# Finale of the graph-attention kernel: the next batch's mean computation is moved ahead on the Vector engine, the Scalar engine's order is changed, and node_max gets two slots

A Trainium2 kernel in raw Bass, reviewed for correctness before it was run.

## The reference

~~~python
import numpy as np
import jax
import jax.numpy as jnp
def _softmax(x, axis=-1):
    return jax.nn.softmax(x, axis=axis)
def _gelu(x):
    return jax.nn.gelu(x, approximate=True)
def _silu(x):
    return jax.nn.silu(x)
def _sigmoid(x):
    return jax.nn.sigmoid(x)
def _layernorm(x, axis=-1, eps=1e-05):
    m = jnp.mean(x, axis=axis, keepdims=True)
    v = jnp.var(x, axis=axis, keepdims=True)
    return (x - m) / jnp.sqrt(v + eps)
def _scatter_add(tgt, idx, src, axis=0):
    return tgt.at[idx].add(src)
def _segment_sum(src, seg, n):
    return jax.ops.segment_sum(src, seg, n)
kernel_name = 'mk_gnn_preln_d1_gnn_r8_a548f8'
def setup_inputs(seed: int=0):
    np.random.seed(seed)
    _w = jnp.asarray
    def _rec_inputs():
        import jax
        import jax.numpy as jnp
        _gk = jax.random.key(seed)
        x = -0.0002117 + 1 * jax.random.normal(jax.random.fold_in(_gk, 1), (6250, 256), jnp.float32)
        _s = jax.random.randint(jax.random.fold_in(_gk, 2), (100000,), 0, 6250, jnp.int32)
        _d = jax.random.randint(jax.random.fold_in(_gk, 3), (100000,), 0, 6250, jnp.int32)
        _loop = jnp.arange(6250, dtype=jnp.int32)
        src = jnp.concatenate([_s, _d, _loop])
        dst = jnp.concatenate([_d, _s, _loop])
        _o = jnp.argsort(dst, stable=True)
        src = src[_o]
        dst = dst[_o]
        edge_attr_32 = jax.random.uniform(jax.random.fold_in(_gk, 12), (206250, 32), jnp.float32, 0.0, 1)
        return (x, src, dst, edge_attr_32)
    x, src, dst, edge_attr_32 = _rec_inputs()
    def _L0_gnn_setup():
        import jax, jax.numpy as jnp
        import numpy as np
        N = 12500
        E = 200000
        D_NODE = 256
        D_MSG = 128
        D_RBF = 32
        H = 8
        D_HEAD = D_MSG // H
        key = jax.random.key(seed)
        ks = jax.random.split(key, 12)
        x = jax.random.normal(ks[0], (N, D_NODE), dtype=jnp.float32)
        rbf = jax.random.uniform(ks[1], (E, D_RBF), dtype=jnp.float32)
        dst = jax.random.randint(ks[2], (E,), 0, N)
        r = jax.random.randint(ks[3], (E,), 1, N)
        src = (dst + r) % N
        edge_index = jnp.stack([src, dst]).astype(jnp.int64)
        batch = jnp.zeros((N,), dtype=jnp.int64)
        s = 0.05
        W_n2m = jax.random.normal(ks[4], (D_MSG, D_NODE), dtype=jnp.float32) * s
        W_r2m = jax.random.normal(ks[5], (D_MSG, D_RBF), dtype=jnp.float32) * s
        Wl = jax.random.normal(ks[6], (D_MSG, D_MSG), dtype=jnp.float32) * s
        bl = jnp.zeros((D_MSG,), dtype=jnp.float32)
        Wr = jax.random.normal(ks[7], (D_MSG, D_MSG), dtype=jnp.float32) * s
        br = jnp.zeros((D_MSG,), dtype=jnp.float32)
        We = jax.random.normal(ks[8], (D_MSG, D_MSG), dtype=jnp.float32) * s
        att = jax.random.normal(ks[9], (H, D_HEAD), dtype=jnp.float32) * s
        bias = jnp.zeros((D_MSG,), dtype=jnp.float32)
        W_m2n = jax.random.normal(ks[10], (D_NODE, D_MSG), dtype=jnp.float32) * s
        return {'x': x, 'rbf': rbf, 'edge_index': edge_index, 'batch': batch, 'W_n2m': W_n2m, 'W_r2m': W_r2m, 'Wl': Wl, 'bl': bl, 'Wr': Wr, 'br': br, 'We': We, 'att': att, 'bias': bias, 'W_m2n': W_m2n}
    _L0_gnn_all = _L0_gnn_setup()
    _L0_gnn_in = {k: v for k, v in _L0_gnn_all.items() if k in ('W_n2m', 'W_r2m', 'Wl', 'bl', 'Wr', 'br', 'We', 'att', 'bias', 'W_m2n')}
    del _L0_gnn_all
    return {'x': x, 'src': src, 'dst': dst, 'edge_attr_32': edge_attr_32, 'L0_gnn_W_n2m': _L0_gnn_in['W_n2m'], 'L0_gnn_W_r2m': _L0_gnn_in['W_r2m'], 'L0_gnn_Wl': _L0_gnn_in['Wl'], 'L0_gnn_bl': _L0_gnn_in['bl'], 'L0_gnn_Wr': _L0_gnn_in['Wr'], 'L0_gnn_br': _L0_gnn_in['br'], 'L0_gnn_We': _L0_gnn_in['We'], 'L0_gnn_att': _L0_gnn_in['att'], 'L0_gnn_bias': _L0_gnn_in['bias'], 'L0_gnn_W_m2n': _L0_gnn_in['W_m2n']}
def reference(x, src, dst, edge_attr_32, L0_gnn_W_n2m, L0_gnn_W_r2m, L0_gnn_Wl, L0_gnn_bl, L0_gnn_Wr, L0_gnn_br, L0_gnn_We, L0_gnn_att, L0_gnn_bias, L0_gnn_W_m2n):
    import jax
    import jax.numpy as jnp
    def _L0_gnn_ref(x, rbf, edge_index, batch, W_n2m, W_r2m, Wl, bl, Wr, br, We, att, bias, W_m2n):
        import jax, jax.numpy as jnp
        import numpy as np
        N = 12500
        E = 200000
        D_NODE = 256
        D_MSG = 128
        D_RBF = 32
        H = 8
        D_HEAD = D_MSG // H
        n = x.shape[0]
        h, d = att.shape
        xm = x @ W_n2m.T
        ea = rbf @ W_r2m.T
        src, dst = (edge_index[0], edge_index[1])
        deg = jax.ops.segment_sum(jnp.ones((ea.shape[0],), ea.dtype), dst, num_segments=n)
        loop_attr = jax.ops.segment_sum(ea, dst, num_segments=n) / jnp.maximum(deg, 1.0)[:, None]
        loop_idx = jnp.arange(n, dtype=src.dtype)
        src_f = jnp.concatenate([src, loop_idx])
        dst_f = jnp.concatenate([dst, loop_idx])
        ea_f = jnp.concatenate([ea, loop_attr], axis=0)
        xl = (xm @ Wl.T + bl).reshape(n, h, d)
        xr = (xm @ Wr.T + br).reshape(n, h, d)
        e = (ea_f @ We.T).reshape(-1, h, d)
        u = jax.nn.leaky_relu(xl[src_f] + xr[dst_f] + e, 0.2)
        logits = jnp.einsum('ehd,hd->eh', u, att)
        mx = jax.ops.segment_max(logits, dst_f, num_segments=n)
        p = jnp.exp(logits - mx[dst_f])
        denom = jax.ops.segment_sum(p, dst_f, num_segments=n)
        alpha = p / denom[dst_f]
        msg = xl[src_f] * alpha[:, :, None]
        out = jax.ops.segment_sum(msg, dst_f, num_segments=n).reshape(n, h * d) + bias
        return out @ W_m2n.T
    edge_index = jnp.stack([src, dst])
    batch0 = jnp.zeros((6250,), jnp.int32)
    h = jnp.maximum(_layernorm(x, axis=-1), 0.0)
    x = x + _L0_gnn_ref(h, edge_attr_32, edge_index, batch0, L0_gnn_W_n2m, L0_gnn_W_r2m, L0_gnn_Wl, L0_gnn_bl, L0_gnn_Wr, L0_gnn_br, L0_gnn_We, L0_gnn_att, L0_gnn_bias, L0_gnn_W_m2n)
    return x
_drawn_inputs = setup_inputs
def setup_inputs(seed=0):
    import zlib
    import numpy as np
    out = dict(_drawn_inputs(seed))
    spreads = {'L0_gnn_bl': (0.0, 0.1), 'L0_gnn_br': (0.0, 0.8), 'L0_gnn_bias': (0.0, 0.1)}
    factors = {'edge_attr_32': 8.0,
     'L0_gnn_W_r2m': 8.0,
     'L0_gnn_Wr': 8.0,
     'L0_gnn_We': 8.0,
     'L0_gnn_att': 8.0}
    for name, (base, spread) in spreads.items():
        noise = np.random.default_rng([zlib.crc32(name.encode()), seed]).standard_normal(out[name].shape)
        drawn = base * np.exp(spread * noise) if base else spread * noise
        out[name] = jnp.asarray(drawn.astype(out[name].dtype))
    for name, factor in factors.items():
        out[name] = (out[name] * factor).astype(out[name].dtype)
    return out
~~~

## The kernel before

This version passed the check below.

Parts that the change does not touch are left out, as marked.

~~~python
from contextlib import ExitStack
import numpy as np
import concourse.bass as bass
from concourse import mybir
FP32, BF16, I32 = mybir.dt.float32, mybir.dt.bfloat16, mybir.dt.int32
ALU, ACT, AX = mybir.AluOpType, mybir.ActivationFunctionType, mybir.AxisListType
P = 128
N, D_NODE, D_MSG, D_RBF, HEADS = 6250, 256, 128, 32, 8
D_HEAD = D_MSG // HEADS
E = 206250
TILES = 4
GROUP = TILES * P
SPLIT = 2
PIECE = GROUP // SPLIT
PT = TILES // SPLIT
PIECES = -(-E // PIECE)
OVERLAP = PIECES * PIECE - E
WINDOWS = -(-N // P)
LAST_ROWS = N - (WINDOWS - 1) * P
STEPS = -(-(PIECES + WINDOWS - 1) // SPLIT)
PARTS = 3
HC = D_HEAD + 2
MSG = HEADS * HC
CNT = MSG + 1
AGG = CNT + D_RBF
BIG = 2.0 ** 100
FAR = -2.0 ** 99
NO_NODE = 1 << 20
NO_ROW = WINDOWS * P
EPS = 1e-5
SLOPE = 0.2
RING = 24
SRING = 8
MRING = 3
UNROLL = 48
BATCH = 8
BATCHES = -(-STEPS // BATCH)
MASK_ROWS = BATCHES * BATCH
WALK = SPLIT * MASK_ROWS
META_ROWS = WALK - (WINDOWS - 1)
CHUNKS = -(-MASK_ROWS // P)
LAG = BATCH + 9
ROWS = BATCH * HEADS
SEQ = 2 * SPLIT * BATCH + 1
MASK = PIECE + 1
FIRST = MASK
LAST = FIRST + PIECE
MASKS = LAST + PIECE + 3
XCHUNKS = 6
WRING = 4
FB = 7
FBATCH = WINDOWS // FB
assert FB * FBATCH == WINDOWS
def sweep(eng, start, lo, hi, end, ring, unroll):
    rounds = (hi - lo) // unroll
# ... lines 56 to 64 left out
def one(k):
    return slice(k, k + 1) if isinstance(k, int) else bass.DynSlice(k, 1)
def entries(nc, engine, tab, k, top):
    at_k = slice(SPLIT * k, SPLIT * k + SPLIT) if isinstance(k, int) else bass.DynSlice(SPLIT * k, SPLIT)
    _, values = nc.values_load_multi_w_load_instructions(
        tab[0:1, at_k], engines=[engine], min_val=0, max_val=top,
        skip_runtime_bounds_check_because="the prologue counts the walk's windows and edges within these bounds")
    return values
# ... lines 73 to 82 left out
def gat_kernel(nc, x, src, dst, edge_attr, W_n2m, W_r2m, Wl, bl, Wr, br, We, att, bias, W_m2n, out):
    xl_table = nc.dram_tensor("xl_table", (WINDOWS * P + 1, D_MSG), FP32, kind="Internal").ap()
    meta_dram = nc.dram_tensor("meta_dram", (META_ROWS, 3, PIECE), I32, kind="Internal").ap()
    slot_dram = nc.dram_tensor("slot_dram", (MASK_ROWS, GROUP), BF16, kind="Internal").ap()
    masks_dram = nc.dram_tensor("masks_dram", (WALK, MASKS), BF16, kind="Internal").ap()
    with ExitStack() as ctx:
        def sb(name, shape, dt=FP32):
            return ctx.enter_context(nc.sbuf_tensor(name, shape, dt))
# ... lines 91 to 106 left out
        banks = ctx.enter_context(nc.psum_tensor("banks", [P, 8, 512], FP32))
# ... lines 108 to 116 left out
def prologue(nc, banks, xl_table, meta_dram, slot_dram, masks_dram, inputs,
# ... lines 118 to 124 left out
    with ExitStack() as ctx:
        def sb(name, shape, dt=FP32):
            return ctx.enter_context(nc.sbuf_tensor(name, shape, dt))
        def sem(name):
            return ctx.enter_context(nc.semaphore(name))
# ... lines 130 to 300 left out
        def _(act):
# ... lines 302 to 338 left out
            for w, s, _ in sweep(act, -2, WRING, WINDOWS - 2, WINDOWS, WRING, WRING):
                if inside(w + 2, WINDOWS):
                    if inside(w, WINDOWS):
                        act.wait_ge(hT_done, w + 1)
                    nc.scalar.activation(h[:, s % 2], at(x_sb, w + 2), ACT.Relu, bias=shift[:, one(w + 2)],
                                         scale=rstd[:, one(w + 2)]).then_inc(h_ready, 1)
                if inside(w + 1, WINDOWS):
                    act.wait_ge(hT_done, w + 2)
# ... lines 347 to 415 left out
        def _(dve):
# ... lines 417 to 453 left out
            dve.wait_ge(col_ready, 2)
            nc.vector.tensor_tensor(piece_col[:], entry_col[:], win_col[:], ALU.subtract).then_inc(piece_ready, 2)
            nc.vector.tensor_scalar(plus_base[:], win_col[:], float(P), None, ALU.mult).then_inc(base_ready, 1)
            nc.vector.tensor_scalar(minus_base[:], win_col[:], -float(P), None, ALU.mult).then_inc(base_ready, 1)
# ... lines 458 to 461 left out
            nc.vector.tensor_copy(win_tab[:], walk[0:1, 0]).then_inc(tabs_ready, 1)
            nc.vector.tensor_tensor(walk[0:1, 1], iota_s[0:1, :], walk[0:1, 0], ALU.subtract).then_inc(walk_done, 1)
            dve.wait_ge(walk_done, 3)
            nc.vector.tensor_scalar(edge_tab[:], walk[0:1, 1], float(PIECE), float(E - PIECE), ALU.mult, ALU.min
# ... lines 466 to 483 left out
            def masks_of(to, of, n):
# ... lines 485 to 489 left out
                dve.wait_ge(runs_ready, n)
                nc.vector.tensor_scalar(start, start, -BIG, None, ALU.mult).then_inc(starts_ready, 1)
                dve.wait_ge(starts_ready, n)
                inner, back = start[:, 1:PIECE], start[:, PIECE - 1:0:-1]
# ... lines 494 to 531 left out
            for w, s, r in sweep(dve, 0, WRING, WINDOWS - 2, WINDOWS + 2, WRING, WRING):
# ... lines 533 to 539 left out
                if inside(w - 1, WINDOWS):
                    dve.wait_ge(hi_ready, w)
                    nc.vector.tensor_tensor(rest[:, (s - 1) % WRING], lr_sb[:, (s - 1) % WRING, D_MSG:],
                                            parts_of(xr_parts, w - 1, 0), ALU.subtract).then_inc(rest_ready, 1)
                if inside(w - 2, WINDOWS):
                    dve.wait_ge(mid_ready, w - 1)
                    nc.vector.tensor_tensor(parts_of(xr_parts, w - 2, 2), rest[:, (s - 2) % WRING],
                                            parts_of(xr_parts, w - 2, 1), ALU.subtract).then_inc(lo_ready, 1)
def edge_loop(nc, banks, xl_table, slot_dram, masks_dram, edge_attr,
              xr_parts, ident, ident16, ones, iota_n, node_of, att_pad, Wc2, minus_slot, src_tab, win_tab, edge_tab,
              acc):
    with ExitStack() as ctx:
        def sb(name, shape, dt=FP32):
            return ctx.enter_context(nc.sbuf_tensor(name, shape, dt))
        def sem(name):
            return ctx.enter_context(nc.semaphore(name))
# ... lines 556 to 592 left out
        FULL, GATHERED = SPLIT * 16, TILES * 16
# ... lines 594 to 603 left out
        SET_UP, ACC_PARTS = 4, 7
        TICK, Z = 3, 5
        first, last_turn = -2, STEPS + LAG + 1
        looped = (4 * BATCH - 1, STEPS - 2)
        FORTH, BACK, ENDS, CHAIN, SPREAD, RAISE, TURN, SCALE, RESCALE = 1, 2, 3, 4, 5, 6, 7, 8, 9
# ... lines 609 to 617 left out
        def _(sp):
            for k, s, r in sweep(sp, 0, 4 * BATCH, STEPS, MASK_ROWS, UNROLL, UNROLL):
                if inside(k, STEPS):
# ... lines 621 to 626 left out
                    if inside(k - SRING, STEPS):
                        sp.wait_ge(ohT_ready, k - SRING + 1)
                    sp.dma_start(slot_bc[:, s % SRING], slot_dram[one(k)].broadcast_to([P, GROUP])
                                 ).then_inc(slots_in[s % SRING], 16)
                b, at_m = r * (UNROLL // BATCH) + s // BATCH, s // BATCH % MRING
                if s % BATCH == 0 and inside(b - MRING, BATCHES):
                    sp.wait_ge(last_ready, b - MRING + 1)
                for h in range(SPLIT):
                    at_row = h * ROWS + s % BATCH * HEADS
                    sp.dma_start(masks[at_row:at_row + HEADS, at_m],
                                 masks_dram[one(SPLIT * k + h)].broadcast_to([HEADS, MASKS])).then_inc(masks_in[at_m], 16)
        @block.gpsimd
        def _(pool):
# ... lines 640 to 740 left out
        def _(act):
            for k, s, r in sweep(act, first, *looped, last_turn, UNROLL, UNROLL):
# ... lines 743 to 747 left out
                if has(b):
                    act.wait_ge(spread_done, b + 1)
                    if inside(b - 1, BATCHES):
                        act.wait_ge(node_saved, 2 * b)
                        node = last_node[:, ((s - SCALE) // BATCH - 2) % 3]
                        nc.scalar.activation(factor[:], factor_ps, ACT.Identity, bias=node[:, 1:2], scale=node[:, 0:1]
                                             ).then_inc(factor_ready, 1)
                    else:
                        nc.scalar.activation(factor[:], factor_ps, ACT.Copy).then_inc(factor_ready, 1)
                m = s - LAG + 1
                if inside(k - LAG + 1, STEPS):
# ... lines 759 to 764 left out
                    if inside(k - LAG - 1, STEPS):
                        act.wait_ge(agg_done, TICK * (k - LAG))
                    nc.scalar.activation(onehot[:, m % 2], distance[:], ACT.Relu, scale=-1.0, bias=1.0
                                         ).then_inc(oh_ready, TICK)
                if inside(k, STEPS):
                    for h in range(SPLIT):
                        act.wait_ge(z_done, Z * k + (2, Z)[h])
                        if inside(k - 1, STEPS):
                            act.wait_ge(u_ready, Z * (k - 1) + (2, Z)[h])
                        nc.scalar.activation(relu[:, h], z_ps[h], ACT.Relu, scale=1.0 - SLOPE).then_inc(relu_ready, 2 + h)
                if inside(k + 1, STEPS):
                    act.wait_ge(rbfT_done, k + 2)
# ... lines 777 to 794 left out
        def _(dve):
            nc.vector.memset(msg[:, :, :, MSG:CNT], 1.0).then_inc(set_up, 1)
            nc.vector.memset(seq_max[:], -BIG).then_inc(set_up, 1)
            nc.vector.memset(seq_cut[:], -BIG).then_inc(set_up, 1)
            nc.vector.memset(seq_in[:], -BIG).then_inc(set_up, 1)
            dve.wait_ge(set_up, SET_UP)
            for k, s, r in sweep(dve, first, *looped, last_turn, UNROLL, UNROLL):
# ... lines 802 to 808 left out
                    if inside(k - 2, STEPS):
                        dve.wait_ge(z_done, Z * (k - 1))
                    if (s + 2) % BATCH == 3:
                        b = r * (UNROLL // BATCH) + (s + 2) // BATCH
                        if inside(b - 1, BATCHES):
                            dve.wait_ge(node_saved, 2 * b)
                    nc.vector.tensor_scalar(onehotT[:, n], slot_bc[:, q], node_of[:], None, ALU.is_equal
                                            ).then_inc(ohT_ready, 1)
                    if (s + 2) % BATCH == BATCH - 1:
                        b = r * (UNROLL // BATCH) + (s + 2) // BATCH
                        dve.wait_ge(ohT_ready, k + 3)
                        if inside(b - 3, BATCHES):
                            dve.wait_ge(factor_ready, b - 1)
                        node, column = last_node[:, (s + 2) // BATCH % 3], onehotT[:, n, GROUP - 1:GROUP]
                        nc.vector.tensor_copy(node[:, 0:1], column).then_inc(node_saved, 1)
                        nc.vector.tensor_scalar(node[:, 1:2], column, -1.0, 1.0, ALU.mult, ALU.add
                                                ).then_inc(node_saved, 1)
                if inside(a, STEPS):
                    w_sum = entries(nc, mybir.EngineType.DVE, win_tab, a, WINDOWS - 1)
                if inside(a, STEPS):
                    if isinstance(a, int) and a == 0:
                        dve.wait_ge(acc_zero, ACC_PARTS)
                    if (s - LAG - 1) % BATCH == 0:
                        b = r * (UNROLL // BATCH) + (s - LAG - 1) // BATCH
                        if inside(b - 1, BATCHES):
                            dve.wait_ge(rescaled, b)
                    for h in range(SPLIT):
                        dve.wait_ge(agg_done, TICK * a + (1, TICK)[h])
                        if inside(a - 1, STEPS) or h:
                            dve.wait_ge(added, TICK * a + h)
                        nc.vector.tensor_tensor(at(acc, w_sum[h]), at(acc, w_sum[h]), U_ps[h], ALU.add
                                                ).then_inc(added, 1 + h)
                m = s - LAG + 1
                if inside(k - LAG + 1, STEPS):
                    row = slice(m % BATCH * HEADS, (m % BATCH + 1) * HEADS)
                    if m % BATCH == 0:
                        b = r * (UNROLL // BATCH) + (s - LAG + 1) // BATCH
                        dve.wait_ge(wT_done, b + 1)
                    if inside(k - LAG - 1, STEPS):
                        dve.wait_ge(agg_done, TICK * (k - LAG))
                    to = msg[:, m % 2, :, 0:MSG].rearrange("p t (h c) -> p t h c", c=HC)
                    nc.vector.tensor_tensor(to[:, :, :, 0:D_HEAD],
                                            xl_g[:, m % RING].rearrange("p t (h d) -> p t h d", d=D_HEAD),
                                            w_ps[:, :, row].unsqueeze(3).broadcast_to([P, TILES, HEADS, D_HEAD]),
                                            ALU.mult).then_inc(msg_ready, TICK - 1)
                    nc.vector.tensor_copy(to[:, :, :, D_HEAD:HC], wm_ps[:, :, row]).then_inc(msg_ready, 1)
                if inside(k, STEPS):
                    for h in range(SPLIT):
                        dve.wait_ge(relu_ready, Z * k + (2, Z)[h])
                        if h == 0 and inside(k - 2, STEPS):
                            dve.wait_ge(L_done, k - 1)
                        nc.vector.scalar_tensor_tensor(out=uT[:, s % 2, h * PIECE:(h + 1) * PIECE], in0=z_ps[h],
                                                       scalar=SLOPE, in1=relu[:, h], op0=ALU.mult, op1=ALU.add
                                                       ).then_inc(u_ready, 2 + h)
                b = batch_at(s, r, FORTH)
                if has(b):
                    par, at_m = (s - FORTH) // BATCH % 2 ^ 1, ((s - FORTH) // BATCH - 1) % MRING
                    rounds = r * (UNROLL // BATCH // MRING) + ((s - FORTH) // BATCH - 1) // MRING + 1
                    dve.wait_ge(L_done, min(b * BATCH + BATCH, STEPS) if isinstance(b, int) else b * BATCH + BATCH)
                    dve.wait_ge(masks_in[at_m], rounds * BATCH * SPLIT * 16)
                    nc.vector.tensor_tensor_scan(forth[:], masks[:, at_m, 0:PIECE], LT_ps[par], -BIG, ALU.add, ALU.max
                                                 ).then_inc(forth_done, 1)
                b = batch_at(s, r, BACK)
                if has(b):
                    at_m = ((s - BACK) // BATCH - 1) % MRING
                    dve.wait_ge(forth_done, b + 1)
                    nc.vector.tensor_tensor_scan(run_max[:, ::-1], masks[:, at_m, PIECE:0:-1], forth[:, ::-1], -BIG,
                                                 ALU.add, ALU.max).then_inc(run_done, 1)
                b = batch_at(s, r, CHAIN)
                if has(b):
                    par = (s - CHAIN) // BATCH % 2 ^ 1
                    found, old, new = by_head(seq_in[:]), by_head(seq_max[:, 1 - par]), by_head(seq_max[:, par])
                    nc.vector.tensor_copy(found[:, :, 0:1], old[:, :, SEQ - 1:SEQ]).then_inc(seq_ready, 1)
                    dve.wait_ge(seq_ready, 3 * b + 3)
                    nc.vector.tensor_tensor_scan(seq_forth[:], seq_cut[:, 0:HEADS * SEQ], seq_in[:], -BIG, ALU.add,
                                                 ALU.max).then_inc(seq_half, 1)
                    dve.wait_ge(seq_half, b + 1)
                    nc.vector.tensor_tensor_scan(seq_max[:, par, ::-1], seq_cut[:, HEADS * SEQ:0:-1],
                                                 seq_forth[:, ::-1], -BIG, ALU.add, ALU.max).then_inc(seq_done, 1)
                    dve.wait_ge(seq_done, b + 1)
                    for e in (0, 1):
                        nc.vector.tensor_copy(end_row[:, e].rearrange("o (h k d) -> o d k h", h=SPLIT, k=BATCH),
                                              new[:, :, 1 + e:SEQ:2].rearrange("o d (k h) -> o d k h", h=SPLIT)
                                              ).then_inc(ends_listed, 1)
                    nc.vector.tensor_tensor(fall[:], old[:, :, SEQ - 1], new[:, :, 0], ALU.subtract
                                            ).then_inc(fall_ready, 1)
                b = batch_at(s, r, RAISE)
                if has(b):
                    par, at_m = (s - RAISE) // BATCH % 2 ^ 1, ((s - RAISE) // BATCH - 1) % MRING
                    dve.wait_ge(ends_ready, b + 1)
                    nc.vector.scalar_tensor_tensor(out=forth[:], in0=masks[:, at_m, FIRST:FIRST + PIECE],
                                                   scalar=ends[:, 0:1], in1=run_max[:], op0=ALU.add, op1=ALU.max
                                                   ).then_inc(firsts_raised, 1)
                    dve.wait_ge(firsts_raised, b + 1)
                    nc.vector.scalar_tensor_tensor(out=run_max[:], in0=masks[:, at_m, LAST:LAST + PIECE],
                                                   scalar=ends[:, 1:2], in1=forth[:], op0=ALU.add, op1=ALU.max
                                                   ).then_inc(run_ready, 1)
                    dve.wait_ge(run_ready, b + 1)
                    nc.vector.tensor_tensor(low[:], LT_ps[par], run_max[:], ALU.subtract).then_inc(below_ready, 1)
                    nc.vector.scalar_tensor_tensor(out=last_max[:], in0=masks[:, at_m, 1:MASK], scalar=-1.0 / BIG,
                                                   in1=run_max[:], op0=ALU.mult, op1=ALU.mult).then_inc(last_ready, 1)
                b = batch_at(s, r, RESCALE)
                if has(b) and inside(b - 1, BATCHES):
                    dve.wait_ge(factor_ready, b + 1)
                    dve.wait_ge(added, TICK * (a + 1))
                    last = acc[:, one(w_sum[SPLIT - 1]), 0:MSG].rearrange("p a (h c) -> p (a h) c", c=HC)
                    nc.vector.tensor_tensor(last, last, factor[:].unsqueeze(2).broadcast_to([P, HEADS, HC]), ALU.mult
                                            ).then_inc(rescaled, 1)
def finale(nc, banks, x, xl_table, xr_parts, ident, ident16, att_bc, Wc, W_outT, bias_col, acc, out):
    with ExitStack() as ctx:
        def sb(name, shape, dt=FP32):
            return ctx.enter_context(nc.sbuf_tensor(name, shape, dt))
        def sem(name):
            return ctx.enter_context(nc.semaphore(name))
        x_in = sb("x_in", [P, 2, FB, D_NODE])
        xl_in = sb("xl_in", [P, 2, FB, D_MSG])
        deg = sb("deg", [P, FB])
        inv_deg = sb("inv_deg", [P, FB])
        mean = sb("mean", [P, FB, D_RBF])
        meanT = sb("meanT", [P, FB, P])
        missing = sb("missing", [P, FB])
        node_max = sb("node_max", [P, FB, HEADS])
        z = sb("z_loop", [P, FB, D_MSG])
        relu_z = sb("relu_z", [P, FB, D_MSG])
        u = sb("u_loop", [P, FB, D_MSG])
        u_att = sb("u_att_loop", [P, FB, D_MSG])
        loop_logit = sb("loop_logit", [P, FB, HEADS])
        top = sb("top", [P, FB, HEADS])
        falls = sb("falls", [P, 2, FB, HEADS])
        weights = sb("weights", [P, 2, FB, HEADS])
        total_old = sb("total_old", [P, FB, HEADS])
        total = sb("total", [P, FB, HEADS])
        inv_total = sb("inv_total", [P, FB, HEADS])
        shares = sb("shares", [P, 2, FB, HEADS])
        old = sb("old", [P, 2, FB, D_MSG])
        own = sb("own", [P, 2, FB, D_MSG])
        gatT = sb("gatT", [P, FB, P])
        result = sb("result", [P, 2, FB, D_NODE])
        (deg_done, missing_done, inv_done, node_max_done, mean_done, meanT_done, meanT_ready, z_done, z_added, relu_done,
         u_done, att_done, logit_done, top_done, falls_done, weights_done, told_done, total_done, itotal_done,
         shares_done, old_done, own_done, gatT_done, gatT_ready, y_done, result_ready, tail_loaded, meanT_zero) = map(sem, (
             "deg_done", "missing_done", "inv_done", "node_max_done", "mean_done", "meanT_done", "meanT_ready",
             "zl_done", "z_added", "relul_done", "ul_done", "attl_done", "logitl_done", "top_done", "falls_done", "weights_done",
             "told_done", "total_done", "itotal_done", "shares_done", "old_done", "own_done", "gatT_done",
             "gatT_ready", "y_done", "result_ready", "tail_loaded", "meanT_zero"))
        xl_loaded, x_loaded = ([sem(f"{name}_loaded{i}") for i in (0, 1)] for name in ("xl", "x"))
        written = [sem(f"written{i}") for i in (0, 1)]
        block = ctx.enter_context(nc.Block())
        T_ps = banks[:, 0:2].rearrange("p b (w d) -> p (b w) d", d=P)
        z_ps = banks[:, 2:4].rearrange("p b (w d) -> p (b w) d", d=D_MSG)
        y_ps = banks[:, 4:8].rearrange("p b (w d) -> p (b w) d", d=D_NODE)
        halves = ((0, 4), (4, FB))
        @block.sync
        def _(sp):
            def rows(table, b, n=FB):
                return table[b * (FB * P):b * (FB * P) + n * P, :].rearrange("(w p) d -> p w d", p=P)
            def load_x(b):
                whole = FB if b < FBATCH - 1 else FB - 1
                sp.dma_start(x_in[:, b % 2, 0:whole], rows(x, b, whole)).then_inc(x_loaded[b % 2], 16)
                if b == FBATCH - 1:
                    sp.dma_start(x_in[0:LAST_ROWS, b % 2, FB - 1], x[N - LAST_ROWS:N, :]).then_inc(tail_loaded, 16)
            for b in (0, 1):
                sp.dma_start(xl_in[:, b], rows(xl_table, b)).then_inc(xl_loaded[b], 16)
            for b in (0, 1):
                load_x(b)
            for b in range(FBATCH):
                if b + 2 < FBATCH:
                    sp.wait_ge(own_done, b + 1)
                    sp.dma_start(xl_in[:, b % 2], rows(xl_table, b + 2)).then_inc(xl_loaded[b % 2], 16)
                sp.wait_ge(result_ready, 2 * (b + 1))
                whole = FB if b < FBATCH - 1 else FB - 1
                sp.dma_start(rows(out, b, whole), result[:, b % 2, 0:whole]).then_inc(written[b % 2], 16)
                if b + 2 < FBATCH:
                    load_x(b + 2)
            sp.dma_start(out[N - LAST_ROWS:N, :], result[0:LAST_ROWS, (FBATCH - 1) % 2, FB - 1]
                         ).then_inc(written[(FBATCH - 1) % 2], 16)
            for i in (0, 1):
                sp.wait_ge(written[i], 16 * (len(range(i, FBATCH, 2)) + (i == (FBATCH - 1) % 2)))
        @block.gpsimd
        def _(pool):
            nc.gpsimd.memset(meanT[:], 0.0).then_inc(meanT_zero, 1)
        @block.tensor
        def _(pe):
            for b in range(-1, FBATCH):
                n = b + 1
                if n < FBATCH:
                    pe.wait_ge(mean_done, n + 1)
                    if b >= 1:
                        pe.wait_ge(gatT_ready, b)
                    for i in range(FB):
                        mm = nc.tensor.transpose(T_ps[0:D_RBF, i], mean[:, i], ident[:])
                    mm.then_inc(meanT_done, 1)
                    if n:
                        pe.wait_ge(z_added, n)
                    for lo, hi in halves:
                        for part in range(PARTS):
                            nc.tensor.matmul(z_ps[:, lo:hi], ident16[:], xr_parts[:, n * FB + lo:n * FB + hi, part],
                                             start=part == 0, stop=False)
                    pe.wait_ge(meanT_ready, n + 1)
                    for i in range(FB):
                        mm = nc.tensor.matmul(z_ps[:, i], meanT[:, i], Wc[:], start=False, stop=i + 1 in (4, FB))
                    mm.then_inc(z_done, 1)
                if b >= 0:
                    pe.wait_ge(old_done, b + 1)
                    pe.wait_ge(own_done, b + 1)
                    pe.wait_ge(meanT_ready, min(n + 1, FBATCH))
                    for i in range(FB):
                        nc.tensor.matmul(T_ps[:, i], old[:, b % 2, i], ident[:], start=True, stop=False)
                        mm = nc.tensor.matmul(T_ps[:, i], own[:, b % 2, i], ident[:], start=False, stop=True)
                    mm.then_inc(gatT_done, 1)
                    pe.wait_ge(gatT_ready, b + 1)
                    if b:
                        pe.wait_ge(result_ready, 2 * b)
                    for lo, hi in halves:
                        for i in range(lo, hi):
                            mm = nc.tensor.matmul(y_ps[:, i], gatT[:, i], W_outT[:], start=True, stop=True)
                        mm.then_inc(y_done, 1)
        @block.scalar
        def _(act):
            for b in range(-1, FBATCH):
                n = b + 1
                if n < FBATCH:
                    act.wait_ge(meanT_done, n + 1)
                    if n == 0:
                        act.wait_ge(meanT_zero, 1)
                    nc.scalar.activation(meanT[0:D_RBF], T_ps[0:D_RBF, 0:FB], ACT.Copy).then_inc(meanT_ready, 1)
                if b >= 0:
                    act.wait_ge(gatT_done, b + 1)
                    if b:
                        act.wait_ge(y_done, 2 * b)
                    nc.scalar.activation(gatT[:], T_ps[:, 0:FB], ACT.Identity, bias=bias_col[:]).then_inc(gatT_ready, 1)
                if n < FBATCH:
                    act.wait_ge(z_added, n + 1)
                    if n:
                        act.wait_ge(u_done, n)
                    nc.scalar.activation(relu_z[:], z[:], ACT.Relu, scale=1.0 - SLOPE).then_inc(relu_done, 1)
                if n < FBATCH:
                    act.wait_ge(falls_done, 2 * n + 2)
                    nc.scalar.activation(weights[:], falls[:], ACT.Exp).then_inc(weights_done, 1)
        @block.vector
        def _(dve):
            def heads(ap):
                return ap.rearrange("p w (h d) -> p w h d", h=HEADS)
            def spread(ap):
                return ap.unsqueeze(3).broadcast_to([P, FB, HEADS, D_HEAD])
            def of(b):
                return acc[:, b * FB:(b + 1) * FB]
            def sums_of(b):
                return of(b)[:, :, 0:MSG].rearrange("p w (h c) -> p w h c", c=HC)
            def means(n):
                if n:
                    dve.wait_ge(meanT_done, n)
                nc.vector.tensor_scalar(deg[:], of(n)[:, :, MSG], 1.0, None, ALU.max).then_inc(deg_done, 1)
                nc.vector.tensor_scalar(missing[:], of(n)[:, :, MSG], 1.0, -1.0, ALU.min, ALU.add
                                        ).then_inc(missing_done, 1)
                dve.wait_ge(deg_done, n + 1)
                nc.vector.reciprocal(inv_deg[:], deg[:]).then_inc(inv_done, 1)
                dve.wait_ge(inv_done, n + 1)
                nc.vector.tensor_tensor(mean[:], of(n)[:, :, CNT:AGG],
                                        inv_deg[:].unsqueeze(2).broadcast_to([P, FB, D_RBF]), ALU.mult
                                        ).then_inc(mean_done, 1)
                dve.wait_ge(missing_done, n + 1)
                nc.vector.scalar_tensor_tensor(
                    out=node_max[:], in0=missing[:].unsqueeze(2).broadcast_to([P, FB, HEADS]), scalar=BIG,
                    in1=sums_of(n)[:, :, :, HC - 1], op0=ALU.mult, op1=ALU.add).then_inc(node_max_done, 1)
            def results(b):
                for half, (lo, hi) in enumerate(halves):
                    dve.wait_ge(y_done, 2 * b + half + 1)
                    if half == 0:
                        dve.wait_ge(x_loaded[b % 2], (b // 2 + 1) * 16)
                        if b >= 2:
                            dve.wait_ge(written[b % 2], (b // 2) * 16)
                    if half and b == FBATCH - 1:
                        dve.wait_ge(tail_loaded, 16)
                    nc.vector.tensor_tensor(result[:, b % 2, lo:hi], y_ps[:, lo:hi], x_in[:, b % 2, lo:hi], ALU.add
                                            ).then_inc(result_ready, 1)
            for b in range(-1, FBATCH):
                n = b + 1
                if n < FBATCH:
                    means(n)
                if b >= 0:
                    dve.wait_ge(weights_done, b + 1)
                    nc.vector.tensor_tensor(total_old[:], sums_of(b)[:, :, :, D_HEAD], weights[:, 0], ALU.mult
                                            ).then_inc(told_done, 1)
                    dve.wait_ge(told_done, b + 1)
                    nc.vector.tensor_tensor(total[:], total_old[:], weights[:, 1], ALU.add).then_inc(total_done, 1)
                    dve.wait_ge(total_done, b + 1)
                    nc.vector.reciprocal(inv_total[:], total[:]).then_inc(itotal_done, 1)
                    dve.wait_ge(itotal_done, b + 1)
                    nc.vector.tensor_tensor(shares[:], weights[:],
                                            inv_total[:].unsqueeze(1).broadcast_to([P, 2, FB, HEADS]), ALU.mult
                                            ).then_inc(shares_done, 1)
                    dve.wait_ge(shares_done, b + 1)
                    if b >= 2:
                        dve.wait_ge(gatT_done, b - 1)
                    nc.vector.tensor_tensor(heads(old[:, b % 2]), sums_of(b)[:, :, :, 0:D_HEAD], spread(shares[:, 0]),
                                            ALU.mult).then_inc(old_done, 1)
                    dve.wait_ge(xl_loaded[b % 2], (b // 2 + 1) * 16)
                    nc.vector.tensor_tensor(heads(own[:, b % 2]), heads(xl_in[:, b % 2]), spread(shares[:, 1]),
                                            ALU.mult).then_inc(own_done, 1)
                if n < FBATCH:
                    dve.wait_ge(z_done, n + 1)
                    dve.wait_ge(xl_loaded[n % 2], (n // 2 + 1) * 16)
                    if n:
                        dve.wait_ge(u_done, n)
                    nc.vector.tensor_tensor(z[:], z_ps[:, 0:FB], xl_in[:, n % 2], ALU.add).then_inc(z_added, 1)
                if b >= 1:
                    results(b - 1)
                if n < FBATCH:
                    dve.wait_ge(relu_done, n + 1)
                    nc.vector.scalar_tensor_tensor(out=u[:], in0=z[:], scalar=SLOPE, in1=relu_z[:],
                                                   op0=ALU.mult, op1=ALU.add).then_inc(u_done, 1)
                    dve.wait_ge(u_done, n + 1)
                    nc.vector.tensor_tensor(u_att[:], u[:], att_bc[:].unsqueeze(1).broadcast_to([P, FB, D_MSG]),
                                            ALU.mult).then_inc(att_done, 1)
                    dve.wait_ge(att_done, n + 1)
                    nc.vector.tensor_reduce(loop_logit[:], heads(u_att[:]), AX.X, ALU.add).then_inc(logit_done, 1)
                    dve.wait_ge(logit_done, n + 1)
                    dve.wait_ge(node_max_done, n + 1)
                    nc.vector.tensor_tensor(top[:], loop_logit[:], node_max[:], ALU.max).then_inc(top_done, 1)
                    dve.wait_ge(top_done, n + 1)
                    nc.vector.tensor_tensor(falls[:, 0], node_max[:], top[:], ALU.subtract
                                            ).then_inc(falls_done, 1)
                    nc.vector.tensor_tensor(falls[:, 1], loop_logit[:], top[:], ALU.subtract).then_inc(falls_done, 1)
            results(FBATCH - 1)
_INS = ["x", "src", "dst", "edge_attr_32"] + ["L0_gnn_" + n for n in (
    "W_n2m", "W_r2m", "Wl", "bl", "Wr", "br", "We", "att", "bias", "W_m2n")]
def kernel(**inputs):
    import concourse.bacc as bacc
    from concourse.bass_utils import run_bass_kernel_spmd as run
    nc = bacc.Bacc("TRN2", target_bir_lowering=False, num_devices=1)
    arrays, args = {}, []
    for name in _INS:
        a = np.ascontiguousarray(inputs[name])
        arrays[f"in_{name}"] = a
        args.append(nc.dram_tensor(f"in_{name}", a.shape, mybir.dt.from_np(a.dtype), kind="ExternalInput").ap())
    args.append(nc.dram_tensor("out_0", (N, D_NODE), FP32, kind="ExternalOutput").ap())
    gat_kernel(nc, *args)
    return run(nc, [arrays], core_ids=[0]).results[0]["out_0"]
~~~

## The change

The finale handles 49 windows in seven batches of seven, and each trip began with a chain of small Vector operations that the Tensor engine had to wait for. The change computes `means(n + 1)` during trip `n`, right after `z` is formed, so the next transposes can start early. `node_max` is given two slots because the next batch's maxima are now written before the current ones are read. On the Scalar engine the leaky-ReLU half moves ahead of the `gatT` evacuation so that the Vector engine gets `relu_z` sooner.

~~~diff
--- before.py
+++ after.py
@@ -926,9 +926,9 @@
         inv_deg = sb("inv_deg", [P, FB])
         mean = sb("mean", [P, FB, D_RBF])
         meanT = sb("meanT", [P, FB, P])
         missing = sb("missing", [P, FB])
-        node_max = sb("node_max", [P, FB, HEADS])
+        node_max = sb("node_max", [P, 2, FB, HEADS])
         z = sb("z_loop", [P, FB, D_MSG])
         relu_z = sb("relu_z", [P, FB, D_MSG])
         u = sb("u_loop", [P, FB, D_MSG])
         u_att = sb("u_att_loop", [P, FB, D_MSG])
@@ -1031,18 +1031,18 @@
                     act.wait_ge(meanT_done, n + 1)
                     if n == 0:
                         act.wait_ge(meanT_zero, 1)
                     nc.scalar.activation(meanT[0:D_RBF], T_ps[0:D_RBF, 0:FB], ACT.Copy).then_inc(meanT_ready, 1)
+                if n < FBATCH:
+                    act.wait_ge(z_added, n + 1)
+                    if n:
+                        act.wait_ge(u_done, n)
+                    nc.scalar.activation(relu_z[:], z[:], ACT.Relu, scale=1.0 - SLOPE).then_inc(relu_done, 1)
                 if b >= 0:
                     act.wait_ge(gatT_done, b + 1)
                     if b:
                         act.wait_ge(y_done, 2 * b)
                     nc.scalar.activation(gatT[:], T_ps[:, 0:FB], ACT.Identity, bias=bias_col[:]).then_inc(gatT_ready, 1)
-                if n < FBATCH:
-                    act.wait_ge(z_added, n + 1)
-                    if n:
-                        act.wait_ge(u_done, n)
-                    nc.scalar.activation(relu_z[:], z[:], ACT.Relu, scale=1.0 - SLOPE).then_inc(relu_done, 1)
                 if n < FBATCH:
                     act.wait_ge(falls_done, 2 * n + 2)
                     nc.scalar.activation(weights[:], falls[:], ACT.Exp).then_inc(weights_done, 1)
         @block.vector
@@ -1068,9 +1068,9 @@
                                         inv_deg[:].unsqueeze(2).broadcast_to([P, FB, D_RBF]), ALU.mult
                                         ).then_inc(mean_done, 1)
                 dve.wait_ge(missing_done, n + 1)
                 nc.vector.scalar_tensor_tensor(
-                    out=node_max[:], in0=missing[:].unsqueeze(2).broadcast_to([P, FB, HEADS]), scalar=BIG,
+                    out=node_max[:, n % 2], in0=missing[:].unsqueeze(2).broadcast_to([P, FB, HEADS]), scalar=BIG,
                     in1=sums_of(n)[:, :, :, HC - 1], op0=ALU.mult, op1=ALU.add).then_inc(node_max_done, 1)
             def results(b):
                 for half, (lo, hi) in enumerate(halves):
                     dve.wait_ge(y_done, 2 * b + half + 1)
@@ -1081,12 +1081,11 @@
                     if half and b == FBATCH - 1:
                         dve.wait_ge(tail_loaded, 16)
                     nc.vector.tensor_tensor(result[:, b % 2, lo:hi], y_ps[:, lo:hi], x_in[:, b % 2, lo:hi], ALU.add
                                             ).then_inc(result_ready, 1)
+            means(0)
             for b in range(-1, FBATCH):
                 n = b + 1
-                if n < FBATCH:
-                    means(n)
                 if b >= 0:
                     dve.wait_ge(weights_done, b + 1)
                     nc.vector.tensor_tensor(total_old[:], sums_of(b)[:, :, :, D_HEAD], weights[:, 0], ALU.mult
                                             ).then_inc(told_done, 1)
@@ -1111,8 +1110,10 @@
                     dve.wait_ge(xl_loaded[n % 2], (n // 2 + 1) * 16)
                     if n:
                         dve.wait_ge(u_done, n)
                     nc.vector.tensor_tensor(z[:], z_ps[:, 0:FB], xl_in[:, n % 2], ALU.add).then_inc(z_added, 1)
+                if n + 1 < FBATCH:
+                    means(n + 1)
                 if b >= 1:
                     results(b - 1)
                 if n < FBATCH:
                     dve.wait_ge(relu_done, n + 1)
@@ -1124,11 +1125,11 @@
                     dve.wait_ge(att_done, n + 1)
                     nc.vector.tensor_reduce(loop_logit[:], heads(u_att[:]), AX.X, ALU.add).then_inc(logit_done, 1)
                     dve.wait_ge(logit_done, n + 1)
                     dve.wait_ge(node_max_done, n + 1)
-                    nc.vector.tensor_tensor(top[:], loop_logit[:], node_max[:], ALU.max).then_inc(top_done, 1)
+                    nc.vector.tensor_tensor(top[:], loop_logit[:], node_max[:, n % 2], ALU.max).then_inc(top_done, 1)
                     dve.wait_ge(top_done, n + 1)
-                    nc.vector.tensor_tensor(falls[:, 0], node_max[:], top[:], ALU.subtract
+                    nc.vector.tensor_tensor(falls[:, 0], node_max[:, n % 2], top[:], ALU.subtract
                                             ).then_inc(falls_done, 1)
                     nc.vector.tensor_tensor(falls[:, 1], loop_logit[:], top[:], ALU.subtract).then_inc(falls_done, 1)
             results(FBATCH - 1)
 _INS = ["x", "src", "dst", "edge_attr_32"] + ["L0_gnn_" + n for n in (
~~~

## The check

The check is the build for the chip, then a run in the instruction-level simulator with its race detector on. The run must end, and the outputs must be finite and agree with the reference within bounds. The ways it can end:

A. it passes
B. a data race: two accesses to the same memory (SBUF, PSUM or DRAM) that nothing orders, a PSUM bank conflict among them
C. a semaphore race: a wait that different increments can meet, or an increment or clear that is not ordered with a wait and can change what the wait sees
D. deadlock or hang: instructions wait on each other for ever, whether the build finds the cycle, the simulator stops, or the run times out
E. NaN or inf turns up in an output or on the way
F. wrong values: finite, but they differ from the reference by more than the check allows
G. a read of memory that was never written or still holds another tile's data, or an access out of bounds
H. the build refuses the kernel: no space, an operand or instruction that the hardware rules do not allow, or a check of the builder such as low-precision accumulation
I. the chip stops the program with an error

## The review, before the run

Constants: WINDOWS = 49, FB = 7, FBATCH = 7. Trips run b = -1..6 with n = b + 1.

**Progress.** Before trip -1, `means(0)` gives mean_done 1. PE then gives meanT_done 1, ACT meanT_ready 1, PE z_done 1 and DVE z_added 1. `means(1)` needs meanT_done 1, which z_done 1 already implies. relu_done 1, falls_done 2 and weights_done 1 follow.

In trip 0, PE needs mean_done 2, which is already given. ACT's relu needs z_added 2, which comes after old/own and z_done 2. PE reaches z_done 2 before its `gatT` transposes, so putting relu before `gatT` closes no cycle. In trip 1, `results(0)` needs y_done 2, which needs gatT_ready 1 from trip 0. The last call is `means(6)` at n = 5. Trip 6 skips the n blocks, and `min(n + 1, FBATCH)` caps its wait at 7. No deadlock found.

**PSUM.** T_ps (banks 0-1) is rewritten only after `pe.wait_ge(gatT_ready, b)` and the earlier meanT_ready wait. z_ps (banks 2-3) is guarded by `z_added`, and y_ps (banks 4-7) by `result_ready`. The `y_ps` halves use separate banks. Safe.

**mean, meanT.** `means(n)` waits `meanT_done, n`, so PE has finished reading `mean`. ACT's rewrite of `meanT` still follows z_done n, because `means(n)` comes after that wait on DVE. Safe.

**node_max.** Slot n % 2 is rewritten by `means(n + 2)` in trip n + 1. That follows `weights_done, b + 1` (n + 1 there), which follows both `falls_done` increments of batch n. Safe.

**shares, weights, falls, top, loop_logit.** ACT still runs `gatT` before the exponential, so weights_done carries old_done and own_done back to DVE. Safe.

**relu_z, z.** `u_done, n` guards the rewrite of `relu_z`. `relu_done` and `u_done` guard the rewrite of `z`. Safe.

**deg, inv_deg.** The reciprocal is covered by `inv_done`. The read of `inv_deg` is covered by mean_done through meanT_done. Safe.

**missing.** This buffer keeps one slot. Its reader is the `scalar_tensor_tensor` that writes `node_max`, signalled by `node_max_done`. Before the change, `dve.wait_ge(node_max_done, n + 1)` in trip n stood between that read and the next write of `missing`. Now `means(n + 1)` runs before that wait.

For n >= 1 another wait stands between. `means(n)` runs in trip n - 1, and its reader is followed by `u` and `dve.wait_ge(u_done, n)`, a wait on a later Vector instruction.

For 0 -> 1 nothing does. After the reader in `means(0)`, DVE waits z_done 1 and xl_loaded, adds `z`, waits meanT_done 1, writes `deg` and writes `missing`. z_done 1 and meanT_done 1 derive from mean_done 1, which was raised before the reader was issued. `if n: dve.wait_ge(u_done, n)` is skipped at n = 0. Only program order separates this read from this write.

**Does program order count?** The Trainium skill's VectorE page says Vector instructions with no wait between them can overlap, but the staleness it measures is read-after-write. The old `node_max` reuse passed with only waits on later Vector instructions (`deg_done`), so in-order completion seems to be credited. The edge loop has an explicit `dve.wait_ge(node_saved, 2 * b)` before the slot of `onehotT` that DVE itself read is overwritten. The finale guards `z` against its own reader in the same way. These suggest that a bare write-after-read on one engine is not accepted. The values would be right either way, since `missing` is rewritten long after the read.

**Shapes, space, numerics.** `node_max[:, n % 2]` is [P, 7, 8], as before. The extra 224 bytes per partition are negligible. The arithmetic is unchanged and nothing is read unwritten.

Least trusted: the single-slot `missing` between `means(0)` and `means(1)`.

A 0.42, B 0.50, C 0.02, D 0.02, E 0.005, F 0.015, G 0.005, H 0.01, I 0.005.

Forecast: B

## The result

The version failed with a data race.

~~~text
RaceCondition: Single-core race (core 0)
WRITE(missing) without proper synchronization with prior op READ(missing) which is DVE instruction #4165, but this WRITE is only synchronized with DVE instructions through #4164.
Prior Instruction I-26325 : DVE TensorScalarPtr wait:S[missing_done]>=1 out=[dt.float32@node_max_set:[[112, 128], [1, 56]]] in=[dt.float32@missing_set:[[7, 128], [1, 7], [0, 8]], 1267650600228229400000000000000, dt.float32@acc_set+17:[[8673, 128], [177, 7], [18, 8]]] op0=AluOpType.mult reverse0=False op1=AluOpType.add reverse1=False apply_transpose=False is_tensor_scalar_addr=False is_scalar_tensor_tensor=True is_tensor_tensor_scan=False negate_second_output=False  update:S[node_max_done]++1
Current Instruction I-26331 : DVE TensorScalarPtr out=[dt.float32@missing_set:[[7, 128], [1, 7]]] in=[dt.float32@acc_set+1383:[[8673, 128], [177, 7]], 1, -1] op0=AluOpType.min reverse0=False op1=AluOpType.add reverse1=False apply_transpose=False is_tensor_scalar_addr=False is_scalar_tensor_tensor=False is_tensor_tensor_scan=False negate_second_output=False  update:S[missing_done]++1
~~~

## The repair

A later version passed the same check. Against the failing version:

~~~diff
--- before.py
+++ after.py
@@ -1052,18 +1052,19 @@
             def spread(ap):
                 return ap.unsqueeze(3).broadcast_to([P, FB, HEADS, D_HEAD])
             def of(b):
                 return acc[:, b * FB:(b + 1) * FB]
             def sums_of(b):
                 return of(b)[:, :, 0:MSG].rearrange("p w (h c) -> p w h c", c=HC)
             def means(n):
                 if n:
                     dve.wait_ge(meanT_done, n)
+                    dve.wait_ge(node_max_done, n)
                 nc.vector.tensor_scalar(deg[:], of(n)[:, :, MSG], 1.0, None, ALU.max).then_inc(deg_done, 1)
                 nc.vector.tensor_scalar(missing[:], of(n)[:, :, MSG], 1.0, -1.0, ALU.min, ALU.add
                                         ).then_inc(missing_done, 1)
                 dve.wait_ge(deg_done, n + 1)
                 nc.vector.reciprocal(inv_deg[:], deg[:]).then_inc(inv_done, 1)
                 dve.wait_ge(inv_done, n + 1)
                 nc.vector.tensor_tensor(mean[:], of(n)[:, :, CNT:AGG],
                                         inv_deg[:].unsqueeze(2).broadcast_to([P, FB, D_RBF]), ALU.mult
                                         ).then_inc(mean_done, 1)
~~~

## Why

The fault is the reuse of the single buffer `missing` between `means(0)` and `means(1)`. In `means`, `missing` is written by the `tensor_scalar` that ends in `.then_inc(missing_done, 1)`. It is read by the later `scalar_tensor_tensor` that writes `node_max[:, n % 2]` and increments `node_max_done`.

The operands in the message name the two calls. MSG is 8 * 18 = 144 and AGG is 145 + 32 = 177. Column MSG of batch n therefore starts at 144 + n * 7 * 177 = 144 + 1239n. The current instruction reads `acc_set+1383`, which gives n = 1. The prior instruction reads `acc_set+17`, which is column HC - 1 of batch 0. It writes `node_max_set` at offset 0, the first slot. So the read belongs to `means(0)` and the write to `means(1)`.

On the Vector engine the order is now as follows:

1. `means(0)` writes `deg`, `missing`, `inv_deg` and `mean`, the last with `mean_done`. The reader of `missing` then raises `node_max_done`.
2. In the trip with n = 0, the engine waits for `z_done` 1 and `xl_loaded`, and adds `z`. The line `if n: dve.wait_ge(u_done, n)` is skipped.
3. `means(1)` waits for `meanT_done` 1, writes `deg`, and writes `missing`.

Both `z_done` 1 and `meanT_done` 1 go back to `mean_done` 1. That increment sits on the Vector instruction just before the reader. This fits the message: the reader is #4165 and the write is synchronised only "through #4164". The write of `deg` in `means(1)` drew no report. Its reader is the reciprocal, which `dve.wait_ge(inv_done, n + 1)` covers.

Before the change, `means(1)` ran at the start of the next trip. By then `dve.wait_ge(node_max_done, n + 1)` had been passed with n = 0, and so had waits on later Vector instructions. Moving `means` ahead put the write in front of all of them.

For m >= 2, `means(m)` runs in the trip with n = m - 1. The wait `u_done, n` there names a Vector instruction issued after the reader in `means(m - 1)`. By the code that orders the two, so only the first reuse is open. The failing run reports that one race and shows nothing about later trips.

The repair is one line, `dve.wait_ge(node_max_done, n)` under `if n:` in `means`. After `means(n - 1)` the count is n, so the wait is for the reader's own increment, and it stands before the rewrite. It is a real ordering of read before write and cures the reuse. For n >= 2 it appears redundant with the `u_done` wait. No run separates the two.

The new Scalar order and the two slots of `node_max` have nothing to do with this race. The repair leaves both as they were, and the repaired version passed. A second slot for `missing` would also remove the conflict at `means(1)`; not run.

## On a chip

Harm on a chip is unlikely, and no run shows any. The Trainium skill's PSUM page calls the VectorE queue strict FIFO, its VectorE page measures staleness only for a read after a write, and the code puts the `z` addition and the `deg` write between this read and the rewrite. That the read has always finished by then is inferred, not stated by a page for this case.

## The review in hindsight

The forecast was right and named the buffer, the pair of calls and the reason. The deciding step was to look for a wait at each reuse of `missing` separately: "For 0 -> 1 nothing does." It traced `z_done` 1 and `meanT_done` 1 back to `mean_done` 1, and saw that `if n: dve.wait_ge(u_done, n)` is skipped at n = 0. The message's #4165 and #4164 say the same.

It also judged from the code whether program order would be credited. The edge loop's `node_saved` wait and the `u_done` guard on `z` both protect a buffer against a reader on the writer's own engine.

One small flaw: it says `mean_done` 1 "was raised before the reader was issued". The increment comes when the `mean` instruction completes, and the only wait between the two is on `missing_done`. The code does not show that the reader was issued later. The argument needs only that `mean_done` does not cover the reader.

## What to carry to other kernels

When a block of work is moved a trip earlier, list every buffer it rewrites, not only those given a second slot. For each, find the wait that reaches its last reader on each engine that reads it, and check the first reuse separately, because guards such as `if n:` drop out there. A wait that reaches the instruction just before the reader does not cover the reader, and in this run the race detector did not accept program order on the Vector engine for a write after a read.
